# A change to a kernel

A Trainium2 kernel in raw Bass. Each change is traced through the code before it is run; then its result is given, and at the end why.

## The inputs

From the reference program:

~~~python
kernel_name = 'mk_xattn_ffn_d1_seqx_r8_4ef74f'
~~~

The reference program's inputs, by name, type and shape:

~~~text
x: float32 [32, 128, 128]
ctx_1024: float32 [32, 128, 128]
mask_BxS2_bf1: bool [32, 128]
L0_xattn_Wq: float32 [128, 128]
L0_xattn_Wkv: float32 [256, 128]
L0_xattn_Wc: float32 [128, 128]
L0_ffn_router_w: float32 [8, 128]
L0_ffn_w1: float32 [8, 512, 128]
L0_ffn_b1: float32 [8, 512]
L0_ffn_w2: float32 [8, 128, 512]
L0_ffn_b2: float32 [8, 128]
~~~

## The kernel

This version passes the check below. Parts that the changes do not touch are left out, as marked.

~~~python
import math
from contextlib import ExitStack
import concourse.bass as bass
from concourse import mybir
F32 = mybir.dt.float32
BF16 = mybir.dt.bfloat16
U8 = mybir.dt.uint8
I32 = mybir.dt.int32
U32 = mybir.dt.uint32
ALU = mybir.AluOpType
ACT = mybir.ActivationFunctionType
AX = mybir.AxisListType
P = 128
BATCH, SEQ, D = 32, 128, 128
HEADS = 16
HD = D // HEADS
PAIRS = HEADS // 2
GB = 4
GROUPS = BATCH // GB
GT = GB * SEQ
EPS = 1e-5
EXPERTS, FF = 8, 512
FC = FF // P
HALF = P // 2
SLOT = 2 * HD
# ... lines 26 to 30 left out
SLOTS = 8
# ... lines 32 to 41 left out
RING = 3
# ... lines 43 to 61 left out
VW = 16
# ... lines 63 to 73 left out
def bf16_parts(value):
    import numpy as np
    rest, parts = np.float32(value), []
    for _ in range(3):
        bits = np.array(rest, np.float32).view(np.uint32)
        top = np.array((int(bits) & 0xFFFF0000), np.uint32).view(np.float32)
        parts.append(float(top))
        rest = np.float32(rest - top)
    return parts
def xattn_ffn(nc, x, ctx_t, mask, mask_t, wq_t, wkv_t, wc_t, router_t, w1_t, b1, w2_t, b2, out):
    stack = ExitStack()
    with stack:
        def sb(name, shape, dt=F32):
            return stack.enter_context(nc.sbuf_tensor(name, shape, dt))
        def ps(name, shape, dt=F32):
            return stack.enter_context(nc.psum_tensor(name, shape, dt))
        def sem(name):
            return stack.enter_context(nc.semaphore(name))
        xw = sb("xw", [P, BATCH, WIDE])
        xs = xw[:, :, 0:D]
        logits = xw[:, :, D:WIDE]
        x_t = sb("x_t", [P, GT])
        mask_rows8 = sb("mask_rows8", [GROUPS, GT], U8)
        mask_rows = sb("mask_rows", [GROUPS, GT], BF16)
        mask_cols8 = sb("mask_cols8", [P, BATCH], U8)
        mask_cols = sb("mask_cols", [P, BATCH])
# ... lines 100 to 102 left out
        wkv_sb = sb("wkv_sb", [P, 2 * D])
        wc_wide = sb("wc_wide", [P, WIDE])
        ident_wide = sb("ident_wide", [P, WIDE])
        wc_sb, ident = wc_wide[:, 0:D], ident_wide[:, 0:P]
        ident_b = sb("ident_b", [P, P], BF16)
# ... lines 108 to 113 stand in the diff
            sb(name, [P, BATCH]) for name in ("rstd", "var_eps", "qscale", "mean_diff", "moment_sum", "diff_sq"))
        moments2 = sb("moments2", [P, BATCH, 2])
        rstd2, var_eps2, offset = (sb(name, [P, BATCH]) for name in ("rstd2", "var_eps2", "offset"))
        minus_half = sb("minus_half", [P, 1])
        euler = sb("euler", [P, 1])
        zero = sb("zero", [P, 1])
        xq = sb("xq", [P, GB, D])
        xq_t = sb("xq_t", [P, GT])
        qpart = [sb(f"qpart{i}", [P, GT], BF16) for i in range(3)]
        kpart = [sb(f"kpart{i}", [P, GT], BF16) for i in range(3)]
        krest, qrest = sb("krest", [P, GT]), sb("qrest", [P, GT])
        SW = PAIRS * GT // 2
        stacks = sb("stacks", [P, 2 * RING * SW])
        kstack = [stacks[:, (2 * i) * SW:(2 * i + 1) * SW].bitcast(BF16).rearrange("p (i t) -> p i t", i=PAIRS)
                  for i in range(RING)]
        qstack = [stacks[:, (2 * i + 1) * SW:(2 * i + 2) * SW].bitcast(BF16).rearrange("p (i t) -> p i t", i=PAIRS)
                  for i in range(RING)]
# ... lines 131 to 136 left out
        key_terms, query_terms = (t[0:GROUPS, :].bitcast(BF16)[:, 0:SLOTS * GT].rearrange("g (s t) -> g s t", s=SLOTS)
                                  for t in probs)
        values = [sb(f"values{i}", [P, GB, HEADS, 2 * VW]) for i in range(2)]
        values_at = [t[:].rearrange("p b (i h) c -> p (b i) (h c)", h=2).rearrange("p x (f w) -> p x f w", w=VW)[:, :, 0:4:3, :]
                     for t in values]
        denom = sb("denom", [P, HEADS])
        attn_t = sb("attn_t", [P, 2, SEQ])
        y = sb("y", [P, HEADS, HD])
# ... lines 145 to 156 left out
        before = sb("before", [P, P], BF16)
# ... lines 158 to 164 left out
        row_i = [sb(f"row_i{i}", [P, TOPK, GB], U32) for i in range(RR)]
# ... lines 166 to 172 left out
        def carve(region):
            at = [0]
            def take(words):
                at[0] += words
                assert at[0] <= region.shape[1], (at[0], region.shape)
                return region[:, at[0] - words:at[0]]
            return take
        take = carve(stacks[:])
        found = [take(BATCH * D).rearrange("p (b d) -> p b d", b=BATCH) for _ in range(TOPK)]
        assert 2 * BATCH * D == 4 * SW
# ... lines 183 to 203 left out
        prep = ps("prep", [P, GT])
        tail = ps("tail", [P, GT])
        heads = ps("heads", [P, GT])
        feed = ps("feed", [P, GT])
        shift_ps = prep[:].bitcast(BF16)[0:2 * 4 * PAIRS, 6 * SEQ:7 * SEQ]
        heads_ps = heads[:, 0:2 * SEQ].rearrange("p (h c) -> p h c", c=VW)
        first_total_ps, total_ps = feed[:, GT - EXPERTS:GT], tail[:, GT - EXPERTS:GT]
        rank_ps = [(tail if r == ROUND - 1 else feed)[:, 0:GB * EXPERTS] for r in range(ROUND)]
        proj_ps = prep[:, PROJ:PROJ + WIDE]
        up_ps = [smax[i][:].rearrange("p i q -> p (i q)") for i in range(2)]
        down_ps = [sexp[i][:].rearrange("p i q -> p (i q)")[:, 0:D] for i in range(2)]
        xg_ps = [prep[:, 0:P], heads[:, 0:P]]
        key_terms_d = nc.dram_tensor("key_terms_d", [GROUPS, 2, SLOTS, GT], BF16, kind="Internal").ap()
        query_terms_d = nc.dram_tensor("query_terms_d", [GROUPS, 2, SLOTS, GT], BF16, kind="Internal").ap()
        mask_d = nc.dram_tensor("mask_d", [GROUPS, GT], BF16, kind="Internal").ap()
# ... lines 219 to 225 stand in the diff
        router_loaded = sem("router_loaded")
        xt_turned = sem("xt_turned")
        xt_copied = sem("xt_copied")
        router_centred = sem("router_centred")
        router_set = sem("router_set")
        router_through = sem("router_through")
# ... lines 232 to 238 stand in the diff
        k_loaded = sem("k_loaded")
        q_loaded = sem("q_loaded")
        shift_loaded = [sem(f"shift_loaded{i}") for i in range(2)]
        ident_zero = sem("ident_zero")
        ident_made = sem("ident_made")
        pow_set = sem("pow_set")
# ... lines 245 to 251 stand in the diff
        wq_centred = sem("wq_centred")
        wq_copied = sem("wq_copied")
        values_zero = sem("values_zero")
        values_set = sem("values_set")
        ln_stats = sem("ln_stats")
# ... lines 257 to 259 left out
        ln_scale = sem("ln_scale")
        ctx_masked = sem("ctx_masked")
# ... lines 262 to 266 left out
        k_done = sem("k_done")
        k_split = sem("k_split")
# ... lines 269 to 319 left out
        y_gated = sem("y_gated")
        y_sent = [sem(f"y_sent{i}") for i in range(TRING)]
        found_loaded = [sem(f"found_loaded{i}") for i in range(GROUPS)]
        found_added = sem("found_added")
# ... lines 324 to 334 stand in the diff
        def routed(eng, r, n):
            eng.wait_ge(route_steps[r % RR], ROUTE_STEPS * (r // RR) + n)
        def batches(r):
            return slice(GB * r, GB * (r + 1))
        def rows_gone(eng, r):
            eng.wait_ge(rows_sent[r % RR], 16 * TOPK * GB * (r // RR + 1))
# ... lines 341 to 355 left out
        def table_values(engine, row, t, high):
            return nc.values_load_multi_w_load_instructions(row[0:1, t:min(t + BULK, FIRST if t < FIRST else TILES)], engines=(engine,),
                                                            min_val=0, max_val=high,
                                                            skip_runtime_bounds_check_because="counts of at most TOKENS rows bound it")[1]
        found_d = result_d.rearrange("(k p b) d -> k p b d", k=TOPK, b=BATCH)
# ... lines 361 to 373 stand in the diff
                if g:
                    sp.wait_ge(terms_loaded, 32 * g)
                for tile, terms in ((kstack[g % RING], key_terms_d), (qstack[g % RING], query_terms_d)):
                    src = terms[g].rearrange("h s t -> (h s) t").rearrange("s (o t) -> s o t", o=1)
                    sp.dma_start(tile[SIDE::SLOTS], src.to_broadcast([2 * SLOTS, PAIRS, GT])).then_inc(terms_loaded, 16)
            def load_part(g, part, side):
                if side == "k":
                    sp.wait_ge(k_split, 4 * g + (1, 3, 4)[part])
                    tile, parts, src, landed = kstack[g % RING], K_PARTS, kpart[part], k_loaded
                else:
                    sp.wait_ge(q_split, 4 * g + (1, 3, 4)[part])
                    tile, parts, src, landed = qstack[g % RING], Q_PARTS, qpart[part], q_loaded
                for slot in range(len(parts)):
                    if parts[slot] == part:
                        sp.dma_start(tile[slot::SLOTS], src[:]).then_inc(landed, 16)
            def load_shift(n):
# ... lines 390 to 422 stand in the diff
                    load_terms(g)
                    load_part(g, 0, "k")
                g = feeding(s, 4)
                if g is not None:
                    load_part(g, 1, "k")
                    load_part(g, 2, "k")
                g = feeding(s, 3)
                if g is not None:
                    load_part(g, 0, "q")
                g = feeding(s, 2)
                if g is not None:
                    load_part(g, 1, "q")
# ... lines 435 to 445 stand in the diff
                if s == 13:
                    sp.dma_start(b2_sb[:], b2.to_broadcast([P, EXPERTS * D])).then_inc(bias_loaded, 16)
                if s == 17:
                    sp.wait_ge(consts_made, PAD_CONSTS)
                    sp.dma_start(dispatch_d[EXPERTS * REGION:, :], pad_row[:]).then_inc(idle_rows_stored, 16)
            def load_tile(t, r, at):
                if t >= TRING:
                    sp.wait_ge(y_sent[r], ring_count(t - TRING, r))
                sp.dma_start(xg[r], dispatch_d[bass.ds(at, P), :]).then_inc(xg_loaded[r], 16)
# ... lines 455 to 458 left out
            def store_pad(at):
                sp.dma_start(dispatch_d[bass.ds(at, P), :], pad_row[:]).then_inc(pads_sent, 16)
# ... lines 461 to 468 left out
            for t in range(TILES):
                if t == PADS_AT:
                    sp.wait_ge(table_steps, PADS_STEP)
                    pads = nc.values_load_multi_w_load_instructions(last_row_i[0:1, 0:EXPERTS], engines=(mybir.EngineType.SP,), min_val=0,
                                                                    max_val=EXPERTS * REGION - P,
                                                                    skip_runtime_bounds_check_because="counts of at most TOKENS rows bound it")[1]
# ... lines 475 to 488 left out
            def store_out(g):
                part = slice(GB * g, GB * (g + 1))
                sp.wait_ge(found_added, 2 * (g + 1))
                sp.dma_start(out[:, part, :], xs[:, part, :]).then_inc(out_stored, 16)
# ... lines 493 to 496 left out
            for g in range(FIRST_GROUPS, GROUPS):
                part = slice(GB * g, GB * (g + 1))
# ... lines 499 to 504 left out
        def _(pool):
            nc.gpsimd.memset(ident[:], 0.0).then_inc(ident_zero, 1)
            nc.gpsimd.memset(ident_b[:], 0.0).then_inc(ident_zero, 1)
            nc.gpsimd.memset(centre[:], -1.0 / D).then_inc(ident_zero, 1)
            pool.wait_ge(ident_zero, 3)
            for m, fill in ((ident, 1.0), (centre, 1.0 - 1.0 / D), (ident_b, 1.0)):
                nc.gpsimd.affine_select(out=m[:], in_=m[:], compare_op=ALU.not_equal, fill=fill, base=0,
                                        pattern=[[-1, P]], channel_multiplier=1).then_inc(ident_made, 1)
# ... lines 513 to 526 stand in the diff
                pool.wait_ge(ln_var, part + 1)
# ... lines 528 to 538 stand in the diff
                scale = qscale[:, part].rearrange("p (b o) -> p b o", o=1).to_broadcast([P, GB, D])
                nc.gpsimd.tensor_tensor(xq[:], xs[:, part, :], scale, ALU.mult).then_inc(xq_ready, 1)
            def split_low(g, rest, parts, split):
                pool.wait_ge(split, 4 * g + 3)
                nc.gpsimd.tensor_tensor(parts[2][:], rest[:], parts[1][:], ALU.subtract).then_inc(split, 1)
            def split_shift(n):
                whole, high = shift4[n % 2], high4[n % 2]
                if n >= 2:
                    pool.wait_ge(shift_turned, n - 1)
                pool.wait_ge(max_taken, UNITS * (n + 1))
# ... lines 549 to 573 stand in the diff
                nc.gpsimd.iota(first_row_i[:], [[REGION, EXPERTS]], base=0, channel_multiplier=0).then_inc(iotas_made, 1)
                nc.gpsimd.iota(tile_lim_i[:], [[P - 1, 2], [P, TOKENS // P]], base=0, channel_multiplier=0).then_inc(iotas_made, 1)
                nc.gpsimd.iota(tile_no_i[:], [[1, FIRST]], base=0, channel_multiplier=0).then_inc(iotas_made, 1)
                nc.gpsimd.memset(ones_b[:], 1.0).then_inc(ranks_set, 1)
                nc.gpsimd.memset(before[:], 1.0).then_inc(before_set, 1)
# ... lines 579 to 582 left out
            def row_scale(r):
                at = batches(r)
                pool.wait_ge(ln2_var, r + 1)
                nc.gpsimd.tensor_tensor(rstd2[:, at], var_eps2[:, at],
                                        minus_half[:].to_broadcast([P, GB]), ALU.pow).then_inc(ln2_rstd, 1)
                pool.wait_ge(ln2_rstd, r + 1)
                pool.wait_ge(ln2_minus, r + 1)
                nc.gpsimd.tensor_tensor(offset[:, at], moments2[:, at, 0], rstd2[:, at], ALU.mult).then_inc(offset_made, 1)
# ... lines 591 to 599 left out
            def scale_gap(r):
                routed(pool, r, GAP_STEP)
                pool.wait_ge(ln2_rstd, r + 1)
                nc.gpsimd.tensor_tensor(scaled_gap[r % RR][:], gap[r % RR][:], rstd2[:, batches(r)], ALU.mult).then_inc(gap_scaled, 1)
            def share_ratio(r):
                pool.wait_ge(gap_scaled, r + 1)
                nc.gpsimd.tensor_tensor(ratio[r % RR][:], euler[:].to_broadcast([P, GB]), scaled_gap[r % RR][:], ALU.pow).then_inc(ratio_done, 1)
# ... lines 607 to 622 left out
            def send_next(r):
                if sent[r] == 0:
                    send_ready(r)
                send_row(r, sent[r])
                sent[r] += 1
# ... lines 628 to 639 stand in the diff
                g = feeding(s, 6)
                if g is not None:
                    scale_rows(g)
                g = feeding(s, 5)
                if g is not None:
                    split_low(g, krest, kpart, k_split)
# ... lines 646 to 684 left out
            def store_tile(t, r, first=False):
# ... lines 686 to 689 left out
                nc.gpsimd.indirect_dma_start(
                    out=result_d, out_offset=bass.IndirectOffsetOnAxis(ap=xg[r][:, D + 1:D + 2].bitcast(U32), axis=0),
                    in_=y_out[r][:], in_offset=None, bounds_check=TOPK * TOKENS - 1,
                    oob_is_err=False).then_inc(y_sent[r], 16)
            for t in range(TILES):
                store_tile(t, t % TRING, t == 0)
                between(t)
# ... lines 697 to 704 stand in the diff
                act.wait_ge(k_done, g + 1)
                if g:
                    act.wait_ge(k_loaded, 16 * PART_DMAS * g)
                nc.scalar.activation(kpart[0][:], bank[:], ACT.Copy).then_inc(k_split, 1)
            def split_k_rest(g):
                act.wait_ge(k_split, 4 * g + 2)
                nc.scalar.activation(kpart[1][:], krest[:], ACT.Copy).then_inc(k_split, 1)
# ... lines 712 to 724 left out
            def copy_v(g):
                act.wait_ge(v_done, g + 1)
                act.wait_ge(values_set, min(g, 1) + 1)
                if g >= 2:
                    act.wait_ge(attn_done, GB * (g - 1))
                nc.scalar.activation(values_at[g % 2][:, :, :, 0:HD],
                                     feed[:].rearrange("p (x h d) -> p x h d", h=2, d=HD), ACT.Copy).then_inc(v_copied, 1)
# ... lines 732 to 743 left out
            def copy_attn(n):
# ... lines 745 to 747 left out
                nc.scalar.activation(attn_t[:].rearrange("p c q -> p (c q)"), tail[:, 0:2 * SEQ], ACT.Copy).then_inc(attn_copied, 1)
# ... lines 749 to 763 left out
            def norm_row(r, b):
# ... lines 765 to 769 left out
                nc.scalar.activation(rows_out[r % RR][:, b, 0, 0:D], xs[:, n, :], ACT.Identity, bias=offset[:, n:n + 1],
# ... lines 771 to 777 left out
                nc.scalar.activation(rows[:, :, 1, 0:D], rows[:, :, 0, 0:D], ACT.Copy).then_inc(rows_copied, 1)
            act.wait_ge(wq_centred, 1)
            nc.scalar.activation(wq_c[:], heads[:, 0:D], ACT.Copy).then_inc(wq_copied, 1)
            split_k(0, feed)
            copy_xqt(0, prep)
# ... lines 783 to 795 stand in the diff
                if g is not None:
                    split_k(g, feed)
                g = feeding(s, 5)
                if g is not None:
                    copy_xqt(g, feed)
# ... lines 801 to 829 left out
                if g is not None:
                    split_q(g, feed)
# ... lines 832 to 856 left out
            def load_found(t):
# ... lines 858 to 861 left out
                part = slice(GB * g, GB * (g + 1))
# ... lines 863 to 876 left out
        def _(pe):
            def project_k(g, bank):
                pe.wait_ge(ctx_masked, g + 1)
                nc.tensor.matmul(bank[:], wkv_sb[:, 0:D], ctx_m[g % 2][:], start=True, stop=True).then_inc(k_done, 1)
# ... lines 881 to 888 left out
            def project_v(g):
                ctx_ready(pe, g)
                for b in range(GB):
                    last = nc.tensor.matmul(feed[:, b * D:(b + 1) * D], ctx_sb[g % RING][:, b * SEQ:(b + 1) * SEQ],
                                            wkv_sb[:, D:2 * D], start=True, stop=True)
                last.then_inc(v_done, 1)
            def max_pair(n, u, i):
                m, hp = u // 2, u % 2
                rows, ks = slice(HALF * hp, HALF * (hp + 1)), slice(n % GB * SEQ, (n % GB + 1) * SEQ)
                g = n // GB % RING
                return nc.tensor.matmul(smax[hp][:, i, :], qstack[g][rows, 4 * m + i, ks], kstack[g][rows, 4 * m + i, ks],
                                        start=True, stop=True)
            def exp_pair(n, u, i):
                m, hp = u // 2, 1 - u % 2
                rows, ks = slice(HALF * hp, HALF * (hp + 1)), slice(n % GB * SEQ, (n % GB + 1) * SEQ)
                g = n // GB % RING
# ... lines 905 to 927 left out
            def attend(n):
# ... lines 929 to 932 left out
                for c in range(2):
                    for hp in range(2):
                        for j in range(4):
                            h = 2 * (4 * c + j) + hp
                            last = nc.tensor.matmul(tail[32 * j:32 * (j + 1), c * SEQ:(c + 1) * SEQ],
                                                    values[n // GB % 2][:, n % GB, h, :],
                                                    probs[n % 2][:, h * SEQ:(h + 1) * SEQ], start=hp == 0, stop=hp == 1)
                last.then_inc(attn_done, 1)
            def turn_x(g, n):
                pe.wait_ge(y_ready, n)
                for b in range(GB):
                    last = nc.tensor.transpose(heads[:, b * SEQ:(b + 1) * SEQ], xs[:, GB * g + b, :], ident)
# ... lines 945 to 963 left out
            def rank(r):
# ... lines 965 to 971 left out
                nc.tensor.matmul(rank_ps[r], ones_b[:],
                                 carry[:, r, :].rearrange("p (o e) -> p o e", o=1).to_broadcast([P, GB, EXPERTS]),
# ... lines 974 to 986 left out
            pe.wait_ge(kv_loaded, 16)
            project_k(0, feed)
# ... lines 989 to 991 left out
            project_k(1, tail)
            turn_xq(1, heads)
            project_q(1, heads)
            for s in range(LAST_SLOT + 1):
# ... lines 996 to 1005 left out
                if g is not None:
                    pe.wait_ge(v_copied, g - 1)
                    project_k(g, feed)
                g = feeding(s, 5)
                if g is not None:
                    pe.wait_ge(k_split, 4 * g + 2)
                    turn_xq(g, feed)
# ... lines 1013 to 1023 left out
                if 0 <= a < BATCH:
                    if a == 0:
                        pe.wait_ge(k_split, 6)
# ... lines 1027 to 1035 left out
                if g is not None:
                    project_q(g, feed)
                if s % GB == 1 and s // GB < GROUPS:
                    g = s // GB
                    pe.wait_ge(q_split, 4 * min(g + 1, GROUPS - 1) + 2)
                    if g == 0:
                        pe.wait_ge(k_split, 2)
# ... lines 1043 to 1103 left out
                if t == FIRST:
                    pe.wait_ge(table_steps, TABLE_STEPS)
                if t and bulk_at(t):
                    experts = table_values(mybir.EngineType.PE, expert_of, t, EXPERTS - 1)
                between(t)
# ... lines 1109 to 1117 stand in the diff
                for n in range(first, end):
                    nc.vector.bn_stats(stats[:, n, :], xs[:, n, :]).then_inc(ln_stats, 1)
            def row_moments(part):
                at = slice(*LN_PARTS[part])
                dve.wait_ge(ln_stats, at.stop)
                nc.vector.tensor_tensor(mean_diff[:, at], stats[:, at, 1], stats[:, at, 4], ALU.subtract).then_inc(ln_moments, 1)
                nc.vector.tensor_tensor(moment_sum[:, at], stats[:, at, 2], stats[:, at, 5], ALU.add).then_inc(ln_moments, 1)
                dve.wait_ge(ln_moments, 4 * part + 2)
                nc.vector.scalar_tensor_tensor(out=diff_sq[:, at], in0=mean_diff[:, at], scalar=0.25, in1=mean_diff[:, at],
                                               op0=ALU.mult, op1=ALU.mult).then_inc(ln_moments, 1)
                nc.vector.tensor_scalar(moment_sum[:, at], moment_sum[:, at], 1.0 / D, EPS,
                                        ALU.mult, ALU.add).then_inc(ln_moments, 1)
                dve.wait_ge(ln_moments, 4 * part + 4)
                nc.vector.tensor_tensor(var_eps[:, at], moment_sum[:, at], diff_sq[:, at], ALU.add).then_inc(ln_var, 1)
            def split_rest(g, bank, rest, parts, split):
                dve.wait_ge(split, 4 * g + 1)
                nc.vector.tensor_tensor(rest[:], bank[:], parts[0][:], ALU.subtract).then_inc(split, 1)
# ... lines 1135 to 1143 left out
            def normalise(n):
                dve.wait_ge(heads_done, n + 1)
                nc.vector.reciprocal(denom[:], heads_ps[:, :, HD]).then_inc(denom_done, 1)
# ... lines 1147 to 1149 left out
                nc.vector.tensor_tensor(y[:], heads_ps[:, :, 0:HD],
                                        denom[:].rearrange("p (h o) -> p h o", o=1).to_broadcast([P, HEADS, HD]),
                                        ALU.mult).then_inc(y_ready, 1)
            def row_stats2(n):
                dve.wait_ge(resid_done, n + 1)
                nc.vector.bn_stats(stats2[:, n, :], xs[:, n, :]).then_inc(ln2_stats, 1)
# ... lines 1156 to 1158 left out
            def row_var2(r):
                at = batches(r)
                dve.wait_ge(ln2_moments, at.stop)
                nc.vector.tensor_scalar(moments2[:, at, 0], moments2[:, at, 0], -1.0, None, ALU.mult).then_inc(ln2_minus, 1)
                nc.vector.tensor_scalar(var_eps2[:, at], moments2[:, at, 1], EPS, None, ALU.add).then_inc(ln2_var, 1)
            def ids():
                return iota8[:].rearrange("p (o e) -> p o e", o=1).to_broadcast([P, GB, EXPERTS])
            def wide(t, r):
                return t[r % RR][:].rearrange("p (b o) -> p b o", o=1).to_broadcast([P, GB, EXPERTS])
# ... lines 1168 to 1178 left out
            def mark_number(r, k):
                i = r % RR
                routed(dve, r, (2, 8)[k])
                nc.vector.scalar_tensor_tensor(out=tmp8[i][:], in0=tmp8[i][:], scalar=-float(EXPERTS), in1=ids(),
                                               op0=ALU.mult, op1=ALU.add).then_inc(route_steps[i], 1)
# ... lines 1184 to 1187 left out
            def choose(r, k):
                i = r % RR
                routed(dve, r, (4, 10)[k])
                nc.vector.scalar_tensor_tensor(out=chosen[i][:, k], in0=ids(), scalar=-float(EXPERTS), in1=wide(index, r),
                                               op0=ALU.add, op1=ALU.is_equal).then_inc(route_steps[i], 1)
            def mask_first(r):
                i = r % RR
                routed(dve, r, 5)
                nc.vector.scalar_tensor_tensor(out=masked[i][:], in0=chosen[i][:, 0], scalar=-3.0e38, in1=logits[:, batches(r), :],
                                               op0=ALU.mult, op1=ALU.add).then_inc(route_steps[i], 1)
# ... lines 1198 to 1213 left out
            def row_ranks(r):
                i = r % RR
                dve.wait_ge(ranks_done, r + 1)
                nc.vector.tensor_tensor(tmp8[i][:], rank_ps[r].rearrange("p (b e) -> p b e", b=GB),
                                        first_row[:].rearrange("p (o e) -> p o e", o=1).to_broadcast([P, GB, EXPERTS]),
                                        ALU.add).then_inc(route_steps[i], 1)
            def row_terms(r):
# ... lines 1221 to 1223 left out
                ranks = tmp8[i][:].rearrange("p (o b) e -> p o (b e)", o=1).to_broadcast([P, TOPK, GB * EXPERTS])
                nc.vector.tensor_tensor(both, both, ranks, ALU.mult).then_inc(route_steps[i], 1)
# ... lines 1226 to 1244 left out
            def share_second(r):
                i = r % RR
                routed(dve, r, ROUTE_STEPS - 1)
                nc.vector.tensor_tensor(rows_out[i][:, :, 1, D], rows_out[i][:, :, 0, D], ratio[i][:], ALU.mult).then_inc(route_steps[i], 1)
            steps = [0]
# ... lines 1250 to 1276 stand in the diff
            def const(ins):
                consts[0] += 1
                ins.then_inc(consts_made, 1)
                dve.wait_ge(consts_made, consts[0])
            table = [0]
# ... lines 1282 to 1285 left out
            def spread(t, n):
                return t.rearrange("p (e o) -> p e o", o=1).to_broadcast([1, t.shape[1], n])
            def by_tile(t, n):
                return t.rearrange("p (o e) -> p o e", o=1).to_broadcast([1, n, t.shape[1]])
# ... lines 1290 to 1297 left out
            def table_first(part):
# ... lines 1299 to 1307 left out
                if part == 1:
# ... lines 1309 to 1311 left out
                    link(nc.vector.tensor_scalar(earlier, earlier, -1.0, float(FIRST), ALU.mult, ALU.add))
                    link(nc.vector.scalar_tensor_tensor(out=done, in0=earlier, scalar=0.0, in1=whole, op0=ALU.max, op1=ALU.min))
                if part == 2:
                    link(nc.vector.tensor_scalar(steps_at[:, 0:EXPERTS], whole, -float(P), float(REGION), ALU.mult, ALU.add))
# ... lines 1316 to 1318 left out
                    link(nc.vector.tensor_tensor(first(passed2), first(passed), by_tile(steps_at[:, 0:EXPERTS], FIRST), ALU.mult))
                    link(nc.vector.tensor_reduce(start_f, first(passed2), AX.X, ALU.add))
                    link(nc.vector.scalar_tensor_tensor(out=start_of[:, 0:FIRST], in0=tile_no, scalar=float(P), in1=start_f,
                                                        op0=ALU.mult, op1=ALU.add))
                    assert table[0] == FIRST_STEPS, table[0]
            for s in range(LAST_SLOT + 1):
                m, a, p = s, s - LAG - 1, s - LAG - 2
                if m < BATCH:
# ... lines 1327 to 1333 stand in the diff
                    const(nc.vector.memset(carry[:, 0, :], 0.0))
                    const(nc.vector.memset(pad_row[:], 0.0))
                    const(nc.vector.memset(pad_row[:, D + 1:D + 2].bitcast(I32), DROPPED))
                    assert consts[0] == PAD_CONSTS
# ... lines 1338 to 1348 left out
                if g is not None:
                    split_rest(g, feed, qrest, qpart, q_split)
# ... lines 1351 to 1372 left out
                if g is not None:
                    split_rest(g, feed, krest, kpart, k_split)
# ... lines 1375 to 1421 left out
                    share_first(r)
                    share_second(r)
                if s == LAST_SLOT - 4:
                    dve.wait_ge(sexp_done, UNITS * FIRST_BATCHES)
                    const(nc.vector.tensor_copy(tile_lim, tile_lim_i[:]))
# ... lines 1427 to 1442 stand in the diff
                row_moments2(BATCH - 1)
                mark_equal(r, 0)
                row_var2(r)
                mark_number(r, 0)
# ... lines 1447 to 1474 left out
            def norm_rows(r):
                dve.wait_ge(offset_made, r + 1)
                rows_gone(dve, r - RR)
                for b in range(GB):
                    n = GB * r + b
                    nc.vector.tensor_scalar(rows_out[r % RR][:, b, 0, 0:D], xs[:, n, :], rstd2[:, n:n + 1], offset[:, n:n + 1],
                                            ALU.mult, ALU.add).then_inc(rows_normed, 1)
            def table_second(part):
# ... lines 1483 to 1488 left out
                if part == 1:
                    link(nc.vector.tensor_tensor(over[:, :, 0, :], spread(count, TOKENS // P),
                                                 tile_lim[:, 0:TOKENS // P].rearrange("p (o j) -> p o j", o=1).to_broadcast([1, EXPERTS, TOKENS // P]),
# ... lines 1492 to 1494 left out
                if part == 2:
                    link(nc.vector.tensor_tensor(tiles_of[:, EXPERTS:], ceil_new, floor_ceil[:, :, 0], ALU.subtract))
                    link(nc.vector.scalar_tensor_tensor(out=first_at[:, 0:EXPERTS], in0=done, scalar=float(P), in1=first_row[0:1, :],
                                                        op0=ALU.mult, op1=ALU.add))
                    link(nc.vector.scalar_tensor_tensor(out=first_at[:, EXPERTS:2 * EXPERTS], in0=floor_ceil[:, :, 0], scalar=float(P),
                                                        in1=first_row[0:1, :], op0=ALU.mult, op1=ALU.add))
                if part == 3:
                    link(nc.vector.memset(first_at[:, 2 * EXPERTS:], float(EXPERTS * REGION)))
# ... lines 1503 to 1510 left out
                if part == 6:
                    link(nc.vector.scalar_tensor_tensor(out=steps_at, in0=tiles_of, scalar=-float(P), in1=steps_at,
                                                        op0=ALU.mult, op1=ALU.add))
                    link(nc.vector.tensor_tensor(rest(passed), spread(tile_no[:, 0:REST], 2 * EXPERTS), by_tile(ends[0], REST), ALU.is_ge))
                if part == 7:
                    link(nc.vector.tensor_reduce(expert_f[:, 0:REST], rest(passed), AX.X, ALU.add))
                    link(nc.vector.tensor_tensor(rest(passed2), rest(passed), by_tile(steps_at, REST), ALU.mult))
                    link(nc.vector.tensor_reduce(start_f[:, 0:REST], rest(passed2), AX.X, ALU.add))
                if part == 8:
                    link(nc.vector.scalar_tensor_tensor(out=start_f[:, 0:REST], in0=tile_no[:, 0:REST], scalar=float(P), in1=start_f[:, 0:REST],
                                                        op0=ALU.mult, op1=ALU.add))
                    link(nc.vector.tensor_scalar(start_of[:, FIRST:], start_f[:, 0:REST], first_at[:, 0:1], float(EXPERTS * REGION),
                                                 ALU.add, ALU.min))
                    link(nc.vector.tensor_scalar(start_f[:, 0:REST], expert_f[:, 0:REST], float(EXPERTS), float(EXPERTS), ALU.is_ge, ALU.mult))
                if part == 9:
                    link(nc.vector.tensor_tensor(expert_f[:, 0:REST], expert_f[:, 0:REST], start_f[:, 0:REST], ALU.subtract))
                    link(nc.vector.tensor_scalar(expert_of[:, FIRST:], expert_f[:, 0:REST], float(EXPERTS - 1), None, ALU.min))
                    assert table[0] == TABLE_STEPS, table[0]
            def add_found(g):
                part = slice(GB * g, GB * (g + 1))
                dve.wait_ge(found_loaded[g], 32)
                for k in range(TOPK):
                    nc.vector.tensor_tensor(xs[:, part, :], xs[:, part, :], found[k][:, part, :], ALU.add).then_inc(found_added, 1)
                    if not k:
                        dve.wait_ge(found_added, 2 * g + 1)
            def add_bias(t, i, e):
# ... lines 1537 to 1539 left out
                bias = b1_cols[:, bass.ds(e * FC, FC)].rearrange("p (c o) -> p c o", o=1).to_broadcast([P, FC, P])
# ... lines 1541 to 1564 left out
def kernel(x, ctx_1024, mask_BxS2_bf1, L0_xattn_Wq, L0_xattn_Wkv, L0_xattn_Wc, L0_ffn_router_w, L0_ffn_w1, L0_ffn_b1,
# ... lines 1566 to 1572 left out
    def pair_columns(w_t):
        return w_t.reshape(D, PAIRS, 2, HD).transpose(0, 2, 3, 1).reshape(D, D)
    x, ctx = np.asarray(x), np.asarray(ctx_1024)
    mask = np.asarray(mask_BxS2_bf1).view(np.uint8)
    wkv_t = np.asarray(L0_xattn_Wkv).T
    arrays = {
        "x": lay(x.transpose(1, 0, 2)),
        "ctx_t": lay(ctx.transpose(2, 0, 1).reshape(D, BATCH * SEQ)),
        "mask": lay(mask.reshape(GROUPS, GT)),
        "mask_t": lay(mask.T),
        "wq_t": lay(pair_columns(np.asarray(L0_xattn_Wq).T)),
        "wkv_t": lay(np.concatenate([pair_columns(wkv_t[:, :D]), wkv_t[:, D:]], axis=1)),
# ... lines 1585 to 1592 left out
    args = [nc.dram_tensor(f"{name}_dram", a.shape, mb.dt.from_np(a.dtype), kind="ExternalInput").ap()
# ... lines 1594 to 1598 left out
~~~

## The check

Each version is built for the chip and then run in the instruction-level simulator with its race detector on. The run must end, and the outputs must be finite and agree with the reference within bounds. A version can fail by a data race, a semaphore race, a deadlock, NaN or inf, wrong values, a read of memory that it has not written, or a refusal by the build. The simulator fills memory that was never written with NaN and refuses most reads of bytes that still belong to an earlier tile.

## Change 1, to the kernel above

~~~diff
--- before.py
+++ after.py
@@ -108,6 +108,7 @@
         ctx_sb = [sb(f"ctx{i}", [P, GT]) for i in range(RING)]
         kmask = [sb(f"kmask{i}", [P, GT], BF16) for i in range(RING)]
         kmask8 = [sb(f"kmask8_{i}", [P, GT], U8) for i in range(2)]
+        no_rows = sb("no_rows", [2 * SLOTS, GT])
         ctx_m = [sb(f"ctx_m{i}", [P, GT]) for i in range(2)]
         stats, stats2 = (sb(name, [P, BATCH, 6]) for name in ("stats", "stats2"))
         rstd, var_eps, qscale, mean_diff, moment_sum, diff_sq = (
@@ -219,7 +220,8 @@
         dispatch_d = nc.dram_tensor("dispatch_d", [EXPERTS * REGION + P, ROW], F32, kind="Internal").ap()
         result_d = nc.dram_tensor("result_d", [TOPK * TOKENS, D], F32, kind="Internal").ap()
         masks_loaded = sem("masks_loaded")
-        x_loaded = [sem(f"x_loaded{i}") for i in range(4)]
+        mask_cols_loaded = sem("mask_cols_loaded")
+        x_loaded = [sem(f"x_loaded{i}") for i in range(5)]
         kv_loaded = sem("kv_loaded")
         q_weights_loaded = sem("q_weights_loaded")
         out_weights_loaded = sem("out_weights_loaded")
@@ -232,7 +234,8 @@
         wide_set = sem("wide_set")
         mask_prep = sem("mask_prep")
         mask_stored = sem("mask_stored")
-        kmask_cast = sem("kmask_cast")
+        no_rows_set = sem("no_rows_set")
+        zero_rows = [sem(f"zero_rows{i}") for i in range(2)]
         terms_stored = sem("terms_stored")
         ctx_loaded = [sem(f"ctx_loaded{i}") for i in range(RING)]
         terms_loaded = sem("terms_loaded")
@@ -245,7 +248,6 @@
         iotas_made = sem("iotas_made")
         before_set = sem("before_set")
         ranks_set = sem("ranks_set")
-        cleared = sem("cleared")
         shift_cleared = sem("shift_cleared")
         terms_cleared = sem("terms_cleared")
         centre_set = sem("centre_set")
@@ -324,11 +326,13 @@
         out_stored = sem("out_stored")
         assert EXPERTS == GROUPS
         neg = bf16_parts(-1e9)
-        LN_PARTS = ((0, GB), (GB, 2 * GB), (2 * GB, 4 * GB), (4 * GB, BATCH))
+        LN_PARTS = ((0, GB), (GB, 2 * GB), (2 * GB, 3 * GB), (3 * GB, 4 * GB), (4 * GB, BATCH))
         MASK_STEPS = 8
         def ctx_ready(eng, g):
             eng.wait_ge(ctx_loaded[g % RING], 32 * (g // RING + 1))
         def stack_ready(eng, g):
+            if g < 2:
+                eng.wait_ge(zero_rows[g], 16)
             eng.wait_ge(terms_loaded, 32 * (g + 1))
             eng.wait_ge(k_loaded, 16 * PART_DMAS * (g + 1))
             eng.wait_ge(q_loaded, 16 * PART_DMAS * (g + 1))
@@ -361,13 +365,15 @@
         block = stack.enter_context(nc.Block())
         @block.sync
         def _(sp):
-            sp.dma_start(xs[:, 0:GB, :], x[:, 0:GB, :]).then_inc(x_loaded[0], 16)
-            sp.dma_start(mask_rows8[:], mask).then_inc(masks_loaded, 16)
-            sp.dma_start(mask_cols8[:], mask_t).then_inc(masks_loaded, 16)
+            def load_x(part):
+                at = slice(*LN_PARTS[part])
+                sp.dma_start(xs[:, at, :], x[:, at, :]).then_inc(x_loaded[part], 16)
+            def load_kmask(g):
+                to, of = (kmask8[g], mask) if g < 2 else (kmask[g % RING], mask_d)
+                sp.dma_start(to[:], of[g:g + 1, :].to_broadcast([P, GT])).then_inc(ctx_loaded[g % RING], 16)
             def load_ctx(g):
                 sp.dma_start(ctx_sb[g % RING][:], ctx_t[:, g * GT:(g + 1) * GT]).then_inc(ctx_loaded[g % RING], 16)
-                to, of = (kmask8[g], mask) if g < 2 else (kmask[g % RING], mask_d)
-                sp.dma_start(to[:], of[g:g + 1, :].to_broadcast([P, GT])).then_inc(ctx_loaded[g % RING], 16)
+                load_kmask(g)
             def load_terms(g):
                 if g >= RING:
                     sp.wait_ge(sexp_done, UNITS * GB * (g - RING + 1))
@@ -390,33 +396,33 @@
                 sp.wait_ge(shift_copied, n + 1)
                 rows = qstack[n // GB % RING][SIDE::2 * SLOTS]
                 sp.dma_start(rows[:, :, n % GB * SEQ:(n % GB + 1) * SEQ], shift_t[n % 2][:]).then_inc(shift_loaded[n % 2], 16)
-            load_ctx(0)
-            sp.dma_start(xs[:, GB:2 * GB, :], x[:, GB:2 * GB, :]).then_inc(x_loaded[1], 16)
+            load_x(0)
+            load_kmask(0)
+            sp.dma_start(mask_rows8[:], mask).then_inc(masks_loaded, 16)
+            load_x(1)
             load_ctx(1)
+            load_x(2)
             sp.wait_ge(mask_prep, MASK_STEPS)
             for h in range(2):
                 sp.dma_start(key_terms_d[:, h], key_terms).then_inc(terms_stored, 16)
                 sp.dma_start(query_terms_d[:, h], query_terms).then_inc(terms_stored, 16)
-            sp.dma_start(mask_d, mask_rows[:]).then_inc(mask_stored, 16)
-            sp.wait_ge(cleared, 1)
-            load_part(0, 0, "k")
-            load_part(0, 1, "k")
-            load_part(0, 2, "k")
+            for part in range(3):
+                load_part(0, part, "k")
             sp.wait_ge(terms_stored, 64)
             load_terms(0)
-            sp.dma_start(xs[:, 2 * GB:4 * GB, :], x[:, 2 * GB:4 * GB, :]).then_inc(x_loaded[2], 16)
             for part in range(3):
                 load_part(0, part, "q")
-            sp.wait_ge(cleared, 2)
+            sp.dma_start(mask_d, mask_rows[:]).then_inc(mask_stored, 16)
             load_terms(1)
-            for part in range(3):
-                load_part(1, part, "k")
             sp.wait_ge(mask_stored, 16)
             load_ctx(2)
             for part in range(3):
+                load_part(1, part, "k")
+            zero_to = stacks[SLOTS - 1::SLOTS, 2 * SW:].rearrange("p (o c) -> p o c", c=GT)
+            sp.dma_start(zero_to, no_rows[:].rearrange("p (o c) -> p o c", o=1).to_broadcast([2 * SLOTS, zero_to.shape[1], GT])).then_inc(
+                zero_rows[1], 16)
+            for part in range(3):
                 load_part(1, part, "q")
-            sp.dma_start(xs[:, 4 * GB:, :], x[:, 4 * GB:, :]).then_inc(x_loaded[3], 16)
-            sp.wait_ge(cleared, RING)
             for s in range(BATCH + 1):
                 g = feeding(s, 5)
                 if g is not None:
@@ -435,11 +441,13 @@
                     load_part(g, 2, "q")
                 if s:
                     load_shift(s - 1)
+                if s in (1, 2):
+                    load_x(s + 2)
                 g = feeding(s, 10)
                 if g is not None and g >= RING:
                     sp.wait_ge(v_done, g - RING + 1)
                     load_ctx(g)
-                if s % GB == 0 and s // GB < EXPERTS:
+                if s % GB == GB - 1:
                     sp.dma_start(w2_sb[:, s // GB:s // GB + 1], w2_t[:, s // GB:s // GB + 1]).then_inc(w2_loaded, 16)
                 if s == 9:
                     sp.dma_start(b1_cols[:], b1.rearrange("o (c p) -> p (o c)", p=P), allow_slow_non_contiguous=True).then_inc(bias_loaded, 16)
@@ -513,14 +521,12 @@
             nc.gpsimd.memset(minus_half[:], -0.5).then_inc(pow_set, 1)
             nc.gpsimd.memset(zero[:], 0.0).then_inc(pow_set, 1)
             nc.gpsimd.memset(euler[:], math.e).then_inc(pow_set, 1)
+            nc.gpsimd.memset(query_terms, 0.0).then_inc(terms_cleared, 1)
             pool.wait_ge(pow_set, 3)
-            def clear_stack(i):
-                nc.gpsimd.memset(stacks[:, 2 * i * SW:2 * (i + 1) * SW].bitcast(U32), 0).then_inc(cleared, 1)
             def mask_ctx(g):
                 ctx_ready(pool, g)
-                pool.wait_ge(kmask_cast, min(g, 1) + 1)
-                if g >= 2:
-                    pool.wait_ge(k_done, g - 1)
+                pool.wait_ge(k_done, g - 1)
+                pool.wait_ge(ctx_masked, g)
                 nc.gpsimd.tensor_tensor(ctx_m[g % 2][:], ctx_sb[g % RING][:], kmask[g % RING][:], ALU.mult).then_inc(ctx_masked, 1)
             def query_scale(part):
                 first, end = LN_PARTS[part]
@@ -528,11 +534,11 @@
                 nc.gpsimd.tensor_tensor(rstd[:, first:end], var_eps[:, first:end],
                                         minus_half[:].to_broadcast([P, end - first]), ALU.pow).then_inc(ln_rstd, 1)
                 pool.wait_ge(ln_rstd, part + 1)
-                pool.wait_ge(mask_prep, 2)
+                pool.wait_ge(mask_prep, 1)
                 nc.gpsimd.tensor_tensor(qscale[:, first:end], rstd[:, first:end], mask_cols[:, first:end],
                                         ALU.mult).then_inc(ln_scale, 1)
             def scale_rows(g):
-                pool.wait_ge(ln_scale, (1, 2, 3, 3, 4, 4, 4, 4)[g])
+                pool.wait_ge(ln_scale, min(g, 4) + 1)
                 if g:
                     pool.wait_ge(xqt_done, g)
                 part = slice(GB * g, GB * (g + 1))
@@ -549,25 +555,20 @@
                 nc.gpsimd.tensor_tensor(whole[:, :, 1, :], whole[:, :, 0, :], high[:, :, 0, :], ALU.subtract).then_inc(shift_split, 1)
                 pool.wait_ge(shift_split, 2 * n + 1)
                 nc.gpsimd.tensor_tensor(whole[:, :, 2, :], whole[:, :, 1, :], high[:, :, 1, :], ALU.subtract).then_inc(shift_split, 1)
-            clear_stack(0)
-            mask_ctx(0)
+            def prepare_values(i):
+                nc.gpsimd.memset(values[i][:], 0.0).then_inc(values_zero, 1)
+                pool.wait_ge(values_zero, i + 1)
+                nc.gpsimd.memset(values_at[i][:, :, :, HD:HD + 1], 1.0).then_inc(values_set, 1)
             query_scale(0)
             scale_rows(0)
+            query_scale(1)
             split_low(0, krest, kpart, k_split)
-            query_scale(1)
-            mask_ctx(1)
             scale_rows(1)
             split_low(0, qrest, qpart, q_split)
-            clear_stack(1)
+            prepare_values(0)
             split_low(1, krest, kpart, k_split)
-            clear_stack(2)
-            nc.gpsimd.memset(values[0][:], 0.0).then_inc(values_zero, 1)
-            pool.wait_ge(values_zero, 1)
-            nc.gpsimd.memset(values_at[0][:, :, :, HD:HD + 1], 1.0).then_inc(values_set, 1)
+            query_scale(2)
             split_low(1, qrest, qpart, q_split)
-            nc.gpsimd.memset(values[1][:], 0.0).then_inc(values_zero, 1)
-            pool.wait_ge(values_zero, 2)
-            nc.gpsimd.memset(values_at[1][:, :, :, HD:HD + 1], 1.0).then_inc(values_set, 1)
             def constants():
                 nc.gpsimd.iota(iota_i[:], [[1, EXPERTS]], base=EXPERTS, channel_multiplier=0).then_inc(iotas_made, 1)
                 nc.gpsimd.iota(place_i[:], [[TOKENS, TOPK], [1, BATCH]], base=0, channel_multiplier=BATCH).then_inc(iotas_made, 1)
@@ -628,12 +629,12 @@
             for s in range(LAST_SLOT + 1):
                 if 0 < s <= BATCH:
                     split_shift(s - 1)
-                if s == 0:
-                    query_scale(2)
-                if s == 3:
+                if s == 4:
+                    prepare_values(1)
+                if s == 6:
                     constants()
-                if s == 6:
-                    query_scale(3)
+                if s in (5, 8):
+                    query_scale(3 if s == 5 else 4)
                 g = feeding(s, 7)
                 if g is not None:
                     mask_ctx(g)
@@ -697,8 +698,14 @@
             assert all(sent[r] == TOPK * GB for r in range(ROUND))
         @block.scalar
         def _(act):
+            act.dma_start(ctx_sb[0][:], ctx_t[:, 0:GT]).then_inc(ctx_loaded[0], 16)
+            act.dma_start(mask_cols8[:], mask_t).then_inc(mask_cols_loaded, 16)
+            act.dma_start(wkv_sb[:], wkv_t).then_inc(kv_loaded, 16)
             act.dma_start(wq_sb[:], wq_t).then_inc(q_weights_loaded, 16)
-            act.dma_start(wkv_sb[:], wkv_t).then_inc(kv_loaded, 16)
+            act.wait_ge(no_rows_set, 1)
+            zero_to = stacks[SLOTS - 1::SLOTS, 0:2 * SW].rearrange("p (o c) -> p o c", c=GT)
+            act.dma_start(zero_to, no_rows[:].rearrange("p (o c) -> p o c", o=1).to_broadcast([2 * SLOTS, zero_to.shape[1], GT])).then_inc(
+                zero_rows[0], 16)
             act.dma_start(wc_sb, wc_t).then_inc(out_weights_loaded, 16)
             act.dma_start(router_sb[:], router_t).then_inc(router_loaded, 16)
             def split_k(g, bank):
@@ -783,13 +790,15 @@
             split_k_rest(0)
             split_q(0, prep)
             split_q_rest(0)
+            split_k(1, tail)
             copy_xqt(1, heads)
-            split_k(1, tail)
             split_k_rest(1)
             split_q(1, heads)
             split_q_rest(1)
             for s in range(LAST_SLOT + 1):
                 e, a, p = s - LAG, s - LAG - 1, s - LAG - 2
+                if e == 0:
+                    act.wait_ge(terms_stored, 64)
                 if 0 <= e < BATCH:
                     exp(e, 0)
                 g = feeding(s, 6)
@@ -1109,9 +1118,9 @@
             down(TILES - 1, (TILES - 1) % 2, experts[in_bulk(TILES - 1)])
         @block.vector
         def _(dve):
+            nc.vector.memset(no_rows[:], 0.0).then_inc(no_rows_set, 1)
             nc.vector.memset(key_terms[:, 0:5:2, :], 1.0).then_inc(terms_cleared, 1)
             nc.vector.memset(key_terms[:, 6:8, :], 0.0).then_inc(terms_cleared, 1)
-            nc.vector.memset(query_terms, 0.0).then_inc(terms_cleared, 1)
             for i in range(2):
                 nc.vector.memset(shift[i][:], 0.0).then_inc(shift_cleared, 1)
             def row_stats(first, end):
@@ -1250,27 +1259,33 @@
             def step(ins):
                 steps[0] += 1
                 ins.then_inc(mask_prep, 1)
-            def cast_kmask(g):
+            def mask_first_ctx(g):
                 ctx_ready(dve, g)
-                nc.vector.tensor_copy(kmask[g][:], kmask8[g][:]).then_inc(kmask_cast, 1)
+                if g:
+                    dve.wait_ge(ctx_masked, g)
+                nc.vector.tensor_tensor(ctx_m[g][:], ctx_sb[g][:], kmask8[g][:], ALU.mult).then_inc(ctx_masked, 1)
+            dve.wait_ge(mask_cols_loaded, 16)
+            step(nc.vector.tensor_scalar(mask_cols[:], mask_cols8[:], float(HD) ** -0.5, None, ALU.mult))
             dve.wait_ge(x_loaded[0], 16)
             row_stats(0, GB)
             row_moments(0)
-            cast_kmask(0)
-            dve.wait_ge(masks_loaded, 32)
+            mask_first_ctx(0)
+            dve.wait_ge(masks_loaded, 16)
             step(nc.vector.tensor_copy(mask_rows[:], mask_rows8[:]))
-            step(nc.vector.tensor_scalar(mask_cols[:], mask_cols8[:], float(HD) ** -0.5, None, ALU.mult))
-            dve.wait_ge(mask_prep, 1)
+            dve.wait_ge(mask_prep, 2)
             dve.wait_ge(terms_cleared, 3)
             for s in range(3):
                 step(nc.vector.tensor_scalar(key_terms[:, 2 * s + 1, :], mask_rows[:], -neg[s], neg[s], ALU.mult, ALU.add))
                 step(nc.vector.tensor_copy(query_terms[:, 2 * s + 1, :], mask_rows[:]))
             assert steps[0] == MASK_STEPS
-            cast_kmask(1)
-            split_rest(0, feed, krest, kpart, k_split)
             dve.wait_ge(x_loaded[1], 16)
             row_stats(GB, 2 * GB)
             row_moments(1)
+            split_rest(0, feed, krest, kpart, k_split)
+            mask_first_ctx(1)
+            dve.wait_ge(x_loaded[2], 16)
+            row_stats(2 * GB, 3 * GB)
+            row_moments(2)
             split_rest(0, prep, qrest, qpart, q_split)
             split_rest(1, tail, krest, kpart, k_split)
             consts = [0]
@@ -1327,7 +1342,7 @@
                     take_max(m, 0)
                 if s == 0:
                     split_rest(1, heads, qrest, qpart, q_split)
-                if s == 5:
+                if s == 7:
                     dve.wait_ge(iotas_made, 5)
                     const(nc.vector.tensor_copy(first_row[:], first_row_i[:]))
                     const(nc.vector.tensor_copy(iota8[:], iota_i[:]))
@@ -1427,16 +1442,16 @@
                     const(nc.vector.tensor_copy(tile_no, tile_no_i[:]))
                 if LAST_SLOT - 3 <= s < LAST_SLOT:
                     table_first(s - LAST_SLOT + 3)
-                if s == 0:
-                    dve.wait_ge(x_loaded[2], 16)
-                    row_stats(2 * GB, 4 * GB)
-                    row_moments(2)
-                if s in (1, 2, 3, 4):
-                    if s == 1:
-                        dve.wait_ge(x_loaded[3], 16)
-                    row_stats(GB * (s + 3), GB * (s + 4))
-                    if s == 4:
-                        row_moments(3)
+                if s == 4:
+                    dve.wait_ge(x_loaded[3], 16)
+                    row_stats(3 * GB, 4 * GB)
+                    row_moments(3)
+                if s in (5, 6, 7):
+                    if s == 5:
+                        dve.wait_ge(x_loaded[4], 16)
+                    row_stats((16, 22, 27)[s - 5], (22, 27, 32)[s - 5])
+                    if s == 7:
+                        row_moments(4)
             def route_last(r):
                 row_stats2(BATCH - 1)
                 top_of(r, 0)
~~~

### Trace

1. The diff, hunk by hunk.
- New `no_rows` [16, 512] F32.
- `mask_cols_loaded` is split from `masks_loaded`; `x_loaded` grows to 5.
- `kmask_cast` and `cleared` go; `no_rows_set` and `zero_rows[2]` come.
- `LN_PARTS` becomes 5 parts; `stack_ready` waits `zero_rows[g]` for g < 2.
- SP: `load_x` and `load_kmask`, new prologue order, no stack clears, a zero DMA for rings 1 and 2, x parts 3 and 4 at s = 1, 2, w2 at s % 4 == 3.
- Pool: memset of `query_terms`, no `clear_stack`, new `mask_ctx` waits, `prepare_values(1)` at s = 4, constants at 6, `query_scale` at 5 and 8.
- ACT: ctx 0, mask_cols8, wkv and zero DMAs; `split_k(1)` before `copy_xqt(1)`; a wait on `terms_stored` at e == 0.
- DVE: memset of `no_rows`, `mask_first_ctx`, reordered mask steps, LN parts, constants at s = 7.

2. Do the zeroed rows cover what the full clears covered? `stacks[SLOTS - 1::SLOTS, ...]` takes partitions 7, 15, ..., 127, which is 16. SW = 8·512/2 = 2048 words. Ring 0 is columns 0:4096, seen as [16, 8, 512]; rings 1 and 2 are 4096:12288, seen as [16, 16, 512]. Both views divide evenly, and source and destination are F32. `load_part` writes `tile[slot::SLOTS]` over all pairs and columns, and `load_terms` writes slot `SIDE` fully. `SIDE`, `K_PARTS` and `Q_PARTS` are in left-out lines. Three-way bf16 parts with six products would fill slots 0 to 5, with terms in 6 and slot 7 spare. The printed lines fit that, but do not prove it.

3. Is the zero source ready? ACT has `act.wait_ge(no_rows_set, 1)`. The SP DMA has no such wait. Before it, SP runs `load_part(0, 0, "k")`, which waits `k_split` 1. That increment comes from ACT's `split_k(0)`, which sits behind ACT's own `no_rows_set` wait. The chain DVE memset → ACT → SP orders it.

4. Who reads slot 7? The PE, through `stack_ready`. Group 0 waits `zero_rows[0]` 16 and group 1 waits `zero_rows[1]` 16, which covers ring 2 as well. Group 2 comes later on the same PE stream, so it is covered. Each semaphore has one DMA and one target value. Later loads never touch slot 7 under step 2's reading, so the zeros last.

5. Terms buffers. `terms_cleared` gets 2 from DVE and 1 from Pool, and DVE waits 3. `mask_prep` counts mask_cols 1, mask_rows 2, then six to 8 = `MASK_STEPS`. Pool's `mask_prep` ≥ 1 is met by the mask_cols write, the first `mask_prep` step in the DVE stream. DVE's `wait_ge(mask_prep, 2)` covers mask_rows. `masks_loaded` has one DMA and waits 16; mask_cols8 has its own semaphore. Could exp overwrite `probs` during the store of the aliased terms? `act.wait_ge(terms_stored, 64)` closes that: four DMAs of 16.

6. Context masking. `ctx_loaded[0]` receives 16 from ACT and 16 from SP, and every wait wants 32. DVE writes `ctx_m[0]`, giving `ctx_masked` 1; g = 1 waits 1 and gives 2. Pool at g = 2 waits `ctx_masked` 2 and `k_done` 1, so `ctx_m[0]` has been read by `project_k(0)`. Then g = 3 waits `k_done` 2 and `ctx_masked` 3. At g = 7 the values are 6 and 7. The U8 operand goes into DVE's `tensor_tensor` beside F32; the Trainium skill says streams are converted to fp32, and both start at partition 0. `kmask[0]` and `kmask[1]` are now first written by the loads of g = 3 and 4, which precede their `mask_ctx`. Group 2's kmask is loaded from `mask_d` after `sp.wait_ge(mask_stored, 16)`.

7. The prologue for deadlock.
- SP issues all it needs up to `load_x(2)`, then waits `mask_prep` 8.
- DVE needs mask_cols, x 0, ctx 0, mask rows and Pool's memset; none depends on SP past that wait.
- DVE then does x 1 moments, so Pool's `query_scale(1)` (`ln_var` 2) proceeds; next come `split_rest(0, feed)` and `mask_first_ctx(1)`.
- ACT `split_k(0)`, `copy_xqt(0)` and `split_k_rest(0)` need `k_split` 2, given by DVE. Pool's `split_low(0)` makes `k_split` 4.
- ACT `split_k(1, tail)` needs `k_done` 2 and `k_loaded` for group 0. SP sends the last of those after `k_split` 4, with `cleared` gone.
- `copy_xqt(1, heads)` needs `xqt_done` 2; Pool's `scale_rows(1)` needs only `ln_scale` 2 and `xqt_done` 1.
- DVE `split_rest(1, tail)` waits `k_split` 5, which implies 4, so `krest` is no longer being read.
- SP's `load_part(1, ·, "q")` needs DVE's split at s = 0. That follows `take_max(0, 0)`, which needs stack 0 only.

No cycle appears.

8. LN in the loop. `row_stats` at s = 4 takes rows 12 to 16, so `ln_stats` reaches 16; `row_moments(3)` waits 16 and gives `ln_var` 4. At s = 5, 6, 7 rows 16–22, 22–27 and 27–32 bring 32, and `row_moments(4)` gives `ln_var` 5. Pool asks for 4 at s = 5 and 5 at s = 8. `scale_rows(g)` waits `min(g, 4) + 1`: g = 2 needs 3, made before the loop; g = 3 needs 4; g = 4 needs 5. `feeding` is left out. Read as s = 4g − k it puts g = 3 at s = 6 and g = 4 at s = 10, each after its `query_scale` in Pool order. An earlier slot for g = 3 would block, but other waits (`q_split` 10 at PE s = 5) fit this reading.

9. Does DVE's wait for `x_loaded[3]` at s = 4 form a loop? SP issues it at s = 1 after `load_shift(0)`, which needs `shift_copied` 1. That chain starts from the maxima of batch 0, taken by DVE at s = 0, and Pool's split at s = 1. `load_x(4)` follows batch 1's shift. The slot of the shift copy is left out; nothing printed ties it to DVE past s = 4.

10. Values and constants. `copy_v(0)` needs `values_set` 1, made in the prologue. `copy_v(1)` needs 2, and Pool's `prepare_values(1)` at s = 4 waits only on earlier maxima. PE's `project_k(3)` needs `v_copied` 2 around s = 6, after that. `values[1]` has no earlier user in print. DVE waits `iotas_made` 5 at s = 7; Pool's s = 6 work needs DVE through s = 5, so it is free to run. The w2 condition fires at s = 3, 7, ..., 31: eight loads, indices 0 to 7.

11. Space: `no_rows` costs 2048 bytes per partition. The total cannot be formed from the printed lines. Bank use in PSUM is unchanged; swapping ACT's `tail` and `heads` reads leaves their waits in place.

12. Weighing up: no fault follows from the printed lines. The riskiest new access is the SP zero DMA, which reads `no_rows` and fills slot 7. The `k_split` chain behind `act.wait_ge(no_rows_set, 1)` orders its read, and `eng.wait_ge(zero_rows[g], 16)` orders its readers. What remains open is the unseen value of `SIDE`, the slots of `feeding`, and space. The forecast is a pass.

Verdict before the run: it passes the check (chance of passing: 83 in 100).

### Result

The version passed the check. It also gave the right result on a Trainium2 chip.

## Why change 1 passed

A near version failed with a semaphore race:

~~~text
SemaphoreRace: SP (I-101) increments semaphore 120:zero_rows from 16 to 32 and is not ordered after PE (I-4097)'s wait for it >= 16, which can be met by Activation (I-2650) (incremented it to 16) and also by this update: on hardware the wait may pass after either.
~~~

From that version to this one:

~~~diff
--- before.py
+++ after.py
@@ -236,5 +236,5 @@
         mask_stored = sem("mask_stored")
         no_rows_set = sem("no_rows_set")
-        zero_rows = sem("zero_rows")
+        zero_rows = [sem(f"zero_rows{i}") for i in range(2)]
         terms_stored = sem("terms_stored")
         ctx_loaded = [sem(f"ctx_loaded{i}") for i in range(RING)]
@@ -333,5 +333,5 @@
         def stack_ready(eng, g):
             if g < 2:
-                eng.wait_ge(zero_rows, 16 * (g + 1))
+                eng.wait_ge(zero_rows[g], 16)
             eng.wait_ge(terms_loaded, 32 * (g + 1))
             eng.wait_ge(k_loaded, 16 * PART_DMAS * (g + 1))
@@ -421,5 +421,5 @@
             zero_to = stacks[SLOTS - 1::SLOTS, 2 * SW:].rearrange("p (o c) -> p o c", c=GT)
             sp.dma_start(zero_to, no_rows[:].rearrange("p (o c) -> p o c", o=1).to_broadcast([2 * SLOTS, zero_to.shape[1], GT])).then_inc(
-                zero_rows, 16)
+                zero_rows[1], 16)
             for part in range(3):
                 load_part(1, part, "q")
@@ -706,5 +706,5 @@
             zero_to = stacks[SLOTS - 1::SLOTS, 0:2 * SW].rearrange("p (o c) -> p o c", c=GT)
             act.dma_start(zero_to, no_rows[:].rearrange("p (o c) -> p o c", o=1).to_broadcast([2 * SLOTS, zero_to.shape[1], GT])).then_inc(
-                zero_rows, 16)
+                zero_rows[0], 16)
             act.dma_start(wc_sb, wc_t).then_inc(out_weights_loaded, 16)
             act.dma_start(router_sb[:], router_t).then_inc(router_loaded, 16)
~~~

The easiest place to break is the zero fill of slot 7, now done by two DMAs on different queues. ACT fills ring 0 (`stacks[SLOTS - 1::SLOTS, 0:2 * SW]`) and SP fills rings 1 and 2. PE needs the first fill for group 0 and the second for group 1. `zero_rows = [sem(f"zero_rows{i}") for i in range(2)]` gives each fill its own semaphore, and `eng.wait_ge(zero_rows[g], 16)` can be met only by the fill it names.

The near version used one `zero_rows` with `16 * (g + 1)`. Its message says that SP (I-101) increments it from 16 to 32 without being ordered after PE (I-4097)'s wait for 16, which Activation (I-2650) was meant to meet. SP's DMA could meet group 0's wait with ring 0 unfinished. The Trainium skill's DMA page gives the rule: completions of two DMAs in flight on one semaphore can mix, so a wait for part of their total can pass before the first has landed. The lines that differ are exactly that declaration, the wait and the two increments.

The source is ordered too: ACT waits `no_rows_set`, and SP's `load_part(0, 0, "k")` waits for a `k_split` increment that ACT makes after that wait.

The trace in hindsight. The forecast was right. Step 4 decided it: "Each semaphore has one DMA and one target value", with step 3 ordering the source.

Step 10 is false in "waits only on earlier maxima". Under step 8's own reading of `feeding`, Pool before s = 4 also runs `mask_ctx(2)`, `scale_rows(2)` and `split_low(2, ...)`, which wait on `k_done` 1, `xqt_done` 2 and `k_split` 11. `prepare_values(1)` also waits `values_zero` 2.

Step 7 is false where it says that ACT's `split_k(0)`, `copy_xqt(0)` and `split_k_rest(0)` need `k_split` 2. In print only `split_k_rest(0)` waits for 2; `split_k(0)` waits `k_done` 1 and itself makes `k_split` 1, which DVE's `split_rest` needs before it can make 2. Step 6's "every wait wants 32" holds only for group 0: `ctx_ready` wants 64 for group 3 and 96 for group 6 on `ctx_loaded[0]`. Neither slip changes the forecast.

Step 2's slot map, step 8's `feeding`, step 9's shift copy and step 10's "around s = 6" rested on left-out lines. The pass shows that no deadlock, build refusal for space or unwritten read arose, but does not confirm the guessed slot map itself. The chip run gave the right result.

To carry over. When one clear is split into DMAs issued from two queues, check that a wait for one of them cannot be met by the other's increments; a separate semaphore for each settles it.
